# A change to a kernel

A Trainium2 kernel in Tile. Each change is traced through the code before it is run; then its result is given, and at the end why.

## The inputs

From the reference program:

~~~python
kernel_name = 'mk_macaron_d2_jaxref_r8_47e290'
~~~

The reference program's inputs, by name, type and shape:

~~~text
L0_attn_x: float32 [2, 1024, 128]
L0_attn_W_qkv: float32 [384, 128]
L0_attn_b_qkv: float32 [384]
L0_ffn_Win: float32 [128, 64]
L0_ffn_bin_: float32 [64]
L0_ffn_W1: float32 [64, 16]
L0_ffn_b1: float32 [64, 16]
L0_ffn_W2: float32 [64, 16]
L0_ffn_b2: float32 [64]
L0_ffn_Wout: float32 [64, 128]
L0_ffn_bout: float32 [128]
L1_attn_Wi_f: float32 [772, 128]
L1_attn_conv_w_f: float32 [512, 1, 4]
L1_attn_conv_b_f: float32 [512]
L1_attn_dt_bias_f: float32 [4]
L1_attn_A_log_f: float32 [4]
L1_attn_D_f: float32 [4]
L1_attn_norm_w_f: float32 [256]
L1_attn_Wo_f: float32 [128, 256]
L1_attn_Wi_b: float32 [772, 128]
L1_attn_conv_w_b: float32 [512, 1, 4]
L1_attn_conv_b_b: float32 [512]
L1_attn_dt_bias_b: float32 [4]
L1_attn_A_log_b: float32 [4]
L1_attn_D_b: float32 [4]
L1_attn_norm_w_b: float32 [256]
L1_attn_Wo_b: float32 [128, 256]
L1_ffn_gate_w: float32 [8, 128]
L1_ffn_w1: float32 [8, 128, 448]
L1_ffn_w2: float32 [8, 448, 128]
L1_ffn_w3: float32 [8, 128, 448]
~~~

## The kernel

This version passes the check below. Parts that the changes do not touch are left out, as marked.

~~~python
import heapq
import math
from contextlib import ExitStack
from itertools import chain
import numpy as np
import concourse.bass as bass
import concourse.tile as tile
from concourse import mybir
F32 = mybir.dt.float32
F32R = mybir.dt.float32r
I32 = mybir.dt.int32
AF = mybir.ActivationFunctionType
ALU = mybir.AluOpType
AX = mybir.AxisListType
PSUM = bass.MemoryType.PSUM
DRAM = bass.MemoryType.DRAM
B, T, D = 2, 1024, 128
NB = T // 128
E, CAP = 8, 320
NSLOT = E * CAP
FBS = (128, 128, 128, 64)
YB = 107
EPS = 1e-5
SCALE = 1.0 / math.sqrt(8.0)
BOUND = 40.0
S1, S2, S3, S4, S5 = (0.0, 1.0), (0.0, 1.0), (0.0, 1.0), (0.0, 1.5), (0.0, 1.0)
LG = (0, 1, 1)
MP = (0, 0)
BB = dict(A="0", C="1", Q="0", T="2", R="2", Z="3", Y="4", M="567", X="567")
BC = dict(A="0", C="15", Q="6", T="0", R="2", Z="3", Y="47")
BD = dict(A="0", C="1", Q="0", T="2", R="2", Z="3", Y="4", M="567", X="567")
BE = dict(A="01", M="234567", X="234567")
def _bc(ap, shape):
    return ap.broadcast_to(shape)
def _drive(main, *others):
    streams = (main,) + others
    heap = [(t, i) for i, (t, _, _) in enumerate(streams)]
    heapq.heapify(heap)
    while heap:
        t, i = heapq.heappop(heap)
        _, c, g = streams[i]
        for d in g:
            heapq.heappush(heap, (t + c * d, i))
            break
        else:
            if i == 0:
                return
class Net:
    def __init__(self, ctx, tc, I, out, stages=6):
        self.tc, self.nc, self.I, self.out, self.stages = tc, tc.nc, I, out, stages
        ec = ctx.enter_context
        pool = lambda st, name, **k: st.enter_context(tc.tile_pool(name=name, bufs=1, reuse_waits="tile", **k))
        self.cst = ec(tc.tile_pool(name="cst", bufs=1))
        self.sm = ec(tc.tile_pool(name="sm", bufs=2))
        self.dr = ec(tc.tile_pool(name="dr", bufs=1, space=DRAM))
        self.wp = pool(ctx, "wp")
        k4 = pool(ctx, "k4")
        A = ExitStack()
        self.big = pool(A, "att")
        with ExitStack() as S:
            self.ps, self.k4 = pool(S, "psA", space=PSUM), pool(S, "k4A")
            self.phase(13, False, A="012", B="34567")
            self.setup()
            if stages > 1:
                self.attw()
            self.run(self.start(0))
            if stages == 1:
                self.run(self.start(1))
        self.k4 = k4
        if stages > 1:
            self.md = self.big2 = pool(A, "att2")
            with ExitStack() as S:
                self.ps = pool(S, "psB", space=PSUM)
                self.phase(7, True, A="0", B="0")
                self.prep(0, 0)
                self.guard(0)
                self.attn(0, self.start(1))
                self.prep(1, 0)
                self.guard(1)
                self.attn(1, self.early())
        A.close()
        P = ExitStack()
        self.ps = pool(P, "psC", space=PSUM)
        self.phase(7, False, A="0", B="1", M="4567", X="23")
        self.big, self.mw, self.md = pool(ctx, "rest"), pool(ctx, "mw"), pool(ctx, "mdB")
        if stages > 3:
            self.moew()
        self.lnact = True
        pre = self.moe_pre if stages > 3 else None
        if stages < 6:
            if stages > 2:
                self.run(self.ffn0(1, pre))
            self.tail()
            P.close()
            return
        banks = lambda **k: setattr(self, "banks", k)
        g1 = self.ffn0(1, pre)
        _drive((S1[0], S1[1], self.moe(0)), (0, 1, g1))
        self.run(g1)
        banks(**BB)
        self.lgpool = LG[0]
        self.mambaw()
        self.mulpool = MP[0]
        m0, m1 = self.mamba(0, pre), self.mamba(1, pre)
        _drive((S2[0], S2[1], self.moe(1)), (0, 1, m0))
        banks(**BC)
        self.lgpool = LG[1]
        _drive((0, 1, m0), (S3[0], S3[1], m1))
        banks(**BD)
        self.lgpool = LG[2]
        f0, f1 = (chain(self.moe(b), self.gather(b), self.store(b)) for b in range(B))
        _drive((0, 1, m1), (S4[0], S4[1], f0))
        banks(**BE)
        _drive((0, 1, f1), (S5[0], S5[1], f0))
        P.close()
    def tail(self):
        self.banks = BB
        if self.stages > 3:
            self.run(chain(self.moe(0), self.moe(1)))
        if self.stages > 4:
            self.mambaw()
        for b in range(B):
            if self.stages > 4:
                self.run(self.mamba(b))
            elif self.stages > 3:
                self.run(self.gather(b))
            self.run(self.store(b))
    def store(self, b):
        for i in range(NB):
            self.nc.sync.dma_start(self.out[b, i * 128 : (i + 1) * 128, :], self.x[b][:, i, :])
            yield 0.2
    def early(self):
        if self.stages > 2:
            yield from self.ffn0(0, self.moe_pre if self.stages > 3 else None)
    def phase(self, nt4, shadow, **banks):
        self.nt4, self.shadow, self.banks, self.turn = nt4, shadow, banks, {}
        self.lnact = self.mulpool = self.lgpool = False
    @staticmethod
    def run(gen):
        for _ in gen:
            pass
    def start(self, b):
        yield from self.ffn0(b)
        if self.stages > 1:
            yield from self.qkv(b)
    def pt(self, tag, shape, name):
        q = self.banks[tag]
        k = self.turn[q] = self.turn.get(q, -1) + 1
        return self.ps.tile(shape, F32, name=name, tag="p" + q[k % len(q)], bufs=1)
    def pA(self, shape, name):
        return self.pt("A", shape, name)
    def pB(self, shape, name):
        return self.pt("B", shape, name)
    def t4(self, shape, name, dt=F32):
        return self.k4.tile(shape, dt, name=name, tag="t4", bufs=self.nt4)
    def t1(self, shape, name, bufs, dt=F32, tag=None):
        return self.md.tile(shape, dt, name=name, tag=tag or name, bufs=bufs)
    def ts(self, shape, name, dt=F32):
        n = math.prod(shape[1:])
        tag = "ts1" if n == 1 else "ts16" if n <= 16 else "ts"
        return self.sm.tile(shape, dt, name=name, tag=tag, bufs={"ts1": 16, "ts16": 20, "ts": 18}[tag])
    def ctile(self, name, shape, dt=F32):
        return self.cst.tile(shape, dt, name=name, tag=name)
    def cload(self, name, q=None, pool=None):
        ap = self.I[name]
        t = (pool or self.cst).tile(list(ap.shape), F32, name="c_" + name, tag="c_" + name)
        (q or self.nc.sync).dma_start(t, ap)
        return t
    def setup(self):
        nc, I = self.nc, self.I
        self.x, self.rt, self.lnout, self.lnh, self.ms, self.xc, self.cnt, self.sc = [], {}, {}, {}, {}, {}, {}, {}
        for b in range(B):
            t = self.ctile(f"x{b}", [128, NB, D])
            for n in range(2):
                nc.sync.dma_start(
                    t[:, n * 4 : n * 4 + 4, :], I["x"][b, n * 512 : (n + 1) * 512].rearrange("(i p) d -> p i d", p=128)
                )
            self.x.append(t)
        c = self.cload("consts", nc.scalar)
        self.ident = c[:, 0:128]
# ... lines 181 to 191 left out
        fpk = self.wp.tile([128, 4, D], F32, name="fpk", tag="W2")
# ... lines 193 to 201 left out
        self.V = self.wp.tile([128, 8, D], F32, name="V", tag="W4")
# ... lines 203 to 222 left out
        self.Xd = [self.dr.tile([NSLOT, D], F32, name=f"Xd{b}", tag=f"Xd{b}") for b in range(B)]
        self.Yd = [self.dr.tile([NSLOT, D], F32, name=f"Yd{b}", tag=f"Yd{b}") for b in range(B)]
# ... lines 225 to 230 left out
        self.gate = self.cload("gate", nc.scalar)
    def mambaw(self):
        nc, I = self.nc, self.I
        self.wz = self.wp.tile([128, 512], F32, name="wz", tag="W2")
        nc.sync.dma_start(self.wz, I["wz"])
        nc.gpsimd.tensor_scalar(self.wz, self.wz, 0.5, 0.0, ALU.mult, ALU.add)
        self.wx = self.wp.tile([128, 2, 4, 128], F32, name="wx", tag="W4")
# ... lines 238 to 248 left out
        hb = self.mw.tile([128, 2, 8], F32, name="hb", tag="hb")
        nc.sync.dma_start(hb, I["headp"].partition_broadcast(128))
        self.dtb = hb[:, 0, :]
        self.Abc = self.mw.tile([128, 8], F32, name="Abc", tag="Abc")
# ... lines 253 to 255 left out
        self.Dg = self.mw.tile([128, 4, 128], F32, name="Dg", tag="Dg")
        for j in range(4):
            nc.gpsimd.tensor_scalar(self.Dg[:, j, :], self.ident, dc[:, j : j + 1], 0.0, ALU.mult, ALU.add)
        kr = self.mw.tile([128, 256], F32R, name="kr", tag="kr")
        kc = self.t4([128, 256], "kc")
        nc.sync.dma_start(kc, I["kmask"])
        nc.vector.tensor_copy(kr, kc)
        self.Kr = (kr[:, 0:128], kr[:, 128:256])
    def ln(self, b, h):
        nc = self.nc
        x = self.x[b]
        if self.lnh.get(b) is None:
            small = lambda name, w, n: self.sm.tile([128, NB] + w, F32, name=name, tag=name, bufs=n)
            self.lnh[b] = small("st", [6], 2), small("mv", [2], 3), small("ve", [], 3), small("rs", [], 3), small("nm", [], 3)
            self.lnout[b] = self.t4([128, NB, D], "xn"), self.t4([128, T], "xT")
            st, mv, ve, rs, nm = self.lnh[b]
        else:
            st, mv, ve, rs, nm = self.lnh[b]
            self.lnh[b] = None
        xn, xT = self.lnout[b]
        q = slice(h * 4, h * 4 + 4)
        for i in range(h * 4, h * 4 + 4):
            nc.vector.bn_stats(st[:, i, :], x[:, i, :])
            nc.vector.bn_aggr(mv[:, i, :], st[:, i, :])
        nc.vector.tensor_scalar(ve[:, q], mv[:, q, 1], EPS, None, ALU.add)
        nc.gpsimd.tensor_tensor(rs[:, q], ve[:, q], self.nhalf[:, q], ALU.pow)
        nc.vector.scalar_tensor_tensor(nm[:, q], mv[:, q, 0], -1.0, rs[:, q], ALU.mult, ALU.mult)
        for i in range(h * 4, h * 4 + 4):
            if not self.shadow and (i % 2 or self.lnact):
                nc.scalar.activation(xn[:, i, :], x[:, i, :], AF.Identity, bias=nm[:, i : i + 1], scale=rs[:, i : i + 1])
            else:
                nc.vector.tensor_scalar(xn[:, i, :], x[:, i, :], rs[:, i : i + 1], nm[:, i : i + 1], ALU.mult, ALU.add)
        pt = self.pA([128, 512], "pt")
        for i in range(4):
            nc.tensor.transpose(pt[:, i * 128 : (i + 1) * 128], xn[:, h * 4 + i, :], self.ident)
        (nc.scalar.copy if h == 0 and not self.shadow else nc.vector.tensor_copy)(xT[:, h * 512 : (h + 1) * 512], pt)
    def proj(self, w, xT, n, ps=None):
        if ps is None:
            ps = self.pB([128, 512], "proj")
        self.nc.tensor.matmul(ps, w, xT[:, n * 512 : (n + 1) * 512], start=True, stop=True)
        return ps
    def ffn0(self, b, then=None):
        nc = self.nc
        fb = self.fbias[1 if self.shadow else 0]
        for n in range(2):
            self.ln(b, n)
            xs = self.x[b][:, n * 4 : n * 4 + 4, :]
            nc.gpsimd.tensor_tensor(xs, xs, _bc(fb.unsqueeze(1), [128, 4, D]), ALU.add)
            yield 3.0
        xn, xT = self.lnout[b]
        x = self.x[b].rearrange("p i d -> p (i d)")
        for n in range(2):
            ps = self.proj(self.win2, xT, n)
            sg = self.t4([128, 2, 512], "sg")
            s2 = sg[:, 0]
            if self.shadow:
                nc.vector.tensor_scalar(s2, ps, self.bin2, None, ALU.add)
                g = sg[:, 1]
                rr = self.t4([128, 2, 512], "rr")
                for j in range(8):
                    rj = rr[:, j % 2]
                    nc.vector.tensor_scalar(rj, s2, self.w1c[:, j : j + 1], self.nb1[:, j : j + 1], ALU.mult, ALU.max)
                    if j == 0:
                        nc.vector.tensor_scalar(g, rj, self.w2c[:, 0:1], None, ALU.mult)
                    else:
                        nc.vector.scalar_tensor_tensor(g, rj, self.w2c[:, j : j + 1], g, ALU.mult, ALU.add)
                po = self.pB([128, 4, D], "po")
                for i in range(4):
                    nc.tensor.matmul(po[:, i, :], g[:, i * 128 : (i + 1) * 128], self.wo2h, start=True, stop=True)
            else:
                nc.scalar.activation(s2, ps, AF.Identity, bias=self.bin2)
                r = []
                for j in range(8):
                    if j % 2 == 0:
                        rr = self.t4([128, 2, 512], "r")
                    w = self.w1c[:, j : j + 1]
                    rj = rr[:, j % 2]
                    if j in self.jmax:
                        nc.vector.tensor_scalar(rj, s2, w, self.nb1[:, j : j + 1], ALU.mult, ALU.max)
                    else:
                        nc.scalar.activation(rj, s2, AF.Relu, bias=self.b1c[:, j : j + 1], scale=w)
                    r.append(rj)
                po = self.pB([128, 4, D], "po")
                for i in range(4):
                    for j in range(8):
                        nc.tensor.matmul(
                            po[:, i, :], r[j][:, i * 128 : (i + 1) * 128], self.V[:, j, :], start=(j == 0), stop=(j == 7)
                        )
            xs = x[:, n * 512 : (n + 1) * 512]
            nc.vector.tensor_add(xs, xs, po.rearrange("p i d -> p (i d)"))
            yield 8.0
            if then:
                yield from then(b, n)
    def attw(self):
        nc = self.nc
        self.wqkv = self.cload("wqkv", nc.scalar, self.big)
        self.bqk = self.cload("bqk", nc.scalar, self.big)
        self.bv = self.big.tile([128, D], F32, name="bv", tag="bv")
        nc.scalar.dma_start(self.bv, self.I["bv"].partition_broadcast(128))
        self.cs = self.cload("rope", nc.sync, self.big)
        qk = self.big.tile([128, 3, T], F32R, name="qk", tag="qk")
        self.qS, self.kst = [qk[:, 0, :], qk[:, 1, :]], qk[:, 2, :]
        nc.gpsimd.memset(qk[:, 0:2, :].bitcast(F32), 0.0)
        nc.gpsimd.memset(qk[:, 2, :].bitcast(F32), 1.0)
        self.vaug = [self.big.tile([128, NB, 168], F32, name=f"va{b}", tag=f"va{b}") for b in range(B)]
        for va in self.vaug:
            nc.gpsimd.memset(va, 0.0)
            nc.vector.memset(va[:, :, 0:144].rearrange("p k (h c) -> p k h c", c=9)[:, :, :, 8:9], 1.0)
        self.shift = [self.dr.tile([32, T], F32, name=f"shift{b}", tag=f"shift{b}") for b in range(B)]
        row = self.t4([32, T], "row")
        nc.vector.memset(row, 0.0)
        for b in range(B):
            nc.sync.dma_start(self.shift[b], row)
        self.split = [[] for _ in range(B)]
        self.flag()
    def flag(self):
        nc = self.nc
        sq = self.t4([128, 2, 128], "sq")
        wq = self.wqkv[:, 0:4, :].rearrange("p (a c) m -> p a c m", c=2)[:, :, 0, :]
        nc.vector.tensor_mul(sq, wq, wq)
# ... lines 376 to 386 left out
        fl = self.sm.tile([1, 1], I32, name="fl", tag="fl", bufs=1)
        nc.vector.tensor_scalar(fl, bm, (BOUND / (SCALE * (D + 1))) ** 2, None, ALU.is_gt)
        self.rv = nc.values_load(fl[0:1, 0:1], min_val=0, max_val=1)
    def qkv(self, b):
# ... lines 391 to 394 left out
        xn, xT = self.lnout[b]
        for t in range(2):
# ... lines 397 to 406 left out
            hi, lo = (self.big.tile([128, T], F32R, name="hl", tag="hl", bufs=8) for _ in range(2))
# ... lines 408 to 426 left out
    def guard(self, b):
        nc, tc = self.nc, self.tc
        with tc.If(self.rv > 0):
            if True:
                q, k = (self.t4([128, T], "rot") for _ in range(2))
                for r, (hi, lo) in zip((q, k), self.split[b]):
                    nc.vector.tensor_add(r, hi, lo)
                mxq = self.t1([128, 16, NB], "mxq", 1)
                qm = self.t4([128, T], "qm")
                for h in range(16):
                    nc.vector.tensor_scalar(qm, q, self.headm[:, h : h + 1], None, ALU.mult)
                    for i in range(NB):
                        mh = self.ts([128, 2], "mh")
                        for n in range(2):
                            ps = self.proj(qm[:, i * 128 : (i + 1) * 128], k, n)
                            nc.vector.tensor_reduce(mh[:, n : n + 1], ps, AX.X, ALU.max)
                        nc.vector.tensor_max(mxq[:, h, i : i + 1], mh[:, 0:1], mh[:, 1:2])
                pm = self.pA([128, 128], "pm")
                nc.tensor.transpose(pm, mxq.rearrange("p h i -> p (h i)"), self.ident)
                sh = self.t1([128, 128], "sh", 1)
                nc.vector.tensor_scalar(sh, pm, -1.0, None, ALU.mult)
                shh = self.t1([128, 128], "shh", 1, F32R)
                shl = self.t1([128, 128], "shl", 1, F32R)
                nc.vector.tensor_copy(shh, sh)
                nc.vector.tensor_sub(shl, sh, shh.bitcast(F32))
                for h in range(16):
                    for t, s in enumerate((shh, shl)):
                        nc.sync.dma_start(
                            self.shift[b][2 * h + t, :].rearrange("(i q) -> i q", q=128),
                            s.bitcast(F32)[h * NB : (h + 1) * NB, :],
                        )
    def prep(self, b, hg):
        nc = self.nc
        qhl, khl = self.split[b]
        qS, kst = self.qS[hg % 2], self.kst
        src = slice(hg * 32, hg * 32 + 32)
        for t, (iq, ik) in enumerate(((0, 0), (0, 1), (1, 0))):
            dst = slice(t * 32, t * 32 + 32)
            nc.sync.dma_start(kst.bitcast(F32)[dst, :], khl[ik][src, :])
            nc.sync.dma_start(qS.bitcast(F32)[dst, :], qhl[iq][src, :])
        kS = self.big2.tile([128, 4, T], F32R, name="kS", tag="kS", bufs=2)
        for h in range(4):
            nc.gpsimd.tensor_scalar(kS[:, h, :], kst.bitcast(F32), self.hsel[:, h : h + 1], 1.0, ALU.mult, ALU.mult)
        self.ready = qS, kS
    def shifts(self, b, hg):
        self.nc.sync.dma_start(self.ready[0].bitcast(F32)[96:104, :], self.shift[b][hg * 8 : hg * 8 + 8, :])
        return self.ready
    def attn(self, b, side):
        nc, tc = self.nc, self.tc
        va = self.vaug[b]
        S = {0: self.shifts(b, 0)}
        U = [(hg, n, kb) for hg in range(4) for n in range(2) for kb in range(NB)]
        P, av = {}, {}
        def scores(u):
            hg, n, kb = U[u]
            qS, kS = S[hg]
            P[u] = self.big2.tile([128, 4, 512], F32, name="P", tag="P", bufs=2)
            for pr in range(2):
                sc = self.ps.tile([128, 2, 512], F32, name="sc", tag="p2", bufs=3)
# ... lines 486 to 494 left out
        def values(u):
            hg, n, kb = U[u]
            if kb == 0:
                av[hg, n] = self.ps.tile([128, 512], F32, name="av", tag="av", bufs=1)
# ... lines 499 to 513 left out
        def finish(u):
            hg, n, kb = U[u]
            avs = av.pop((hg, n))
            pT = self.ps.tile([128, 2, 512], F32, name="pT", tag="p2", bufs=3)
# ... lines 518 to 520 left out
            rin = self.sm.tile([128, 4, 4, 1], F32, name="rin", tag="rin", bufs=2)
# ... lines 522 to 526 left out
        p0 = tc.cur_priority
        with tc.manual_schedule(engines={mybir.EngineType.PE, mybir.EngineType.Activation}):
            for u in range(len(U) + 2):
                if u < len(U):
# ... lines 531 to 534 left out
                    scores(u)
                if 0 <= u - 1 < len(U):
                    values(u - 1)
                if u >= 2 and U[u - 2][2] == NB - 1:
                    finish(u - 2)
        with tc.high_priority(offset=tc.cur_priority - p0):
            self.run(side)
    def moew(self):
        nc = self.nc
        self.w13h, self.w13l = [], []
        self.w2 = self.big.tile([128, E, 4, D], F32, name="w2", tag="w2")
        nc.sync.dma_start(self.w2[:, :, 0:3, :], self.I["w2a"])
        for q in range(2):
            nc.sync.dma_start(self.w2[64 * q : 64 * q + 64, q::2, 3, :], self.I["w2b"][:, q::2])
        for e in range(E):
            t = self.big.tile([128, 2, 896], F32R, name="w13", tag=f"w13{e}")
            h, l = t[:, 0], t[:, 1]
            for k, (c0, c1) in enumerate(((0, 256), (256, 512), (512, 704), (704, 896))):
                raw = self.t1([128, c1 - c0], "raw", 6, tag="u")
                nc.sync.dma_start(raw, self.I["w13"][:, e, c0:c1])
                hk, lk = h[:, c0:c1], l[:, c0:c1]
                nc.scalar.activation(hk, raw, AF.Copy, scale=0.5 if k % 2 == 0 else 1.0)
                if k % 2 == 0:
                    nc.vector.scalar_tensor_tensor(lk, raw, 0.5, hk.bitcast(F32), ALU.mult, ALU.subtract)
                else:
                    nc.vector.tensor_sub(lk, raw, hk.bitcast(F32))
            self.w13h.append(h), self.w13l.append(l)
    def route(self, b, h):
        nc = self.nc
        xT = self.lnout[b][1]
        sh3 = [128, 4, E]
        pl = self.pA(sh3, "pl")
        for i in range(4):
            c = h * 4 + i
            nc.tensor.matmul(pl[:, i, :], xT[:, c * 128 : (c + 1) * 128], self.gate, start=True, stop=True)
        st = lambda name, shape=sh3, dt=F32: self.ts(shape, name, dt)
        mx = st("lmx", [128, 4, 1])
        nc.vector.tensor_reduce(mx, pl, AX.X, ALU.max)
        lg = st("lg")
        nc.vector.tensor_tensor(lg, pl, _bc(mx, sh3), ALU.subtract)
        ex = st("ex")
        nc.scalar.activation(ex, lg, AF.Exp)
        sme = st("sme", [128, 4, 1])
        nc.vector.tensor_reduce(sme, ex, AX.X, ALU.add)
        nc.vector.reciprocal(sme, sme)
        p = st("p")
        nc.vector.tensor_tensor(p, ex, _bc(sme, sh3), ALU.mult)
        desc = self.desc.rearrange("p (i e) -> p i e", e=E)
        ohs, ms = [], []
        cur = p
        for k in range(2):
            m = st(f"m{k}", [128, 4, 1])
            nc.vector.tensor_reduce(m, cur, AX.X, ALU.max)
            eq = st(f"eq{k}")
            nc.vector.tensor_tensor(eq, cur, _bc(m, sh3), ALU.is_equal)
            nc.vector.tensor_mul(eq, eq, desc)
            mm = st(f"mm{k}", [128, 4, 1])
            nc.vector.tensor_reduce(mm, eq, AX.X, ALU.max)
            oh = st(f"oh{k}")
            nc.vector.tensor_tensor(oh, eq, _bc(mm, sh3), ALU.is_equal)
            ohs.append(oh), ms.append(m)
            if k == 0:
                cur = st("p2")
                nc.vector.scalar_tensor_tensor(cur, oh, -2.0, p, ALU.mult, ALU.add)
        small = lambda name, w, dt=F32, n=2: self.sm.tile([128] + w, dt, name=name, tag=name, bufs=n)
        if h == 0:
            self.rt[b] = small("ix", [2, NB], I32), small("ixg", [2, NB], I32), small("wk", [2, NB])
            self.cnt[b] = small("cnt", [E, 4])
        ix, ixg, wk = self.rt[b]
        M = st("M", [128, E, 4])
        nc.vector.tensor_add(M.rearrange("p e i -> p i e"), ohs[0], ohs[1])
        Mf = M.rearrange("p e i -> p (e i)")
        inc = self.cnt[b] if h == 0 else st("inc", [128, E, 4])
        nc.vector.tensor_tensor_scan(inc.rearrange("p e i -> p (e i)"), self.scanm, Mf, 0.0, ALU.mult, ALU.add)
        pp = self.pA([128, E * 4], "pp")
        nc.tensor.matmul(pp, self.Um1, Mf, start=True, stop=False)
        if h == 1:
            tot = st("tot", [128, E, 4])
            nc.vector.tensor_tensor(tot, inc, _bc(self.cnt[b][:, :, 3:4], [128, E, 4]), ALU.add)
            inc = tot
        nc.tensor.matmul(pp, self.ones, inc.rearrange("p e i -> p (e i)"), start=False, stop=True)
        big = st("big", [128, E * 4])
        nc.vector.tensor_scalar(big, pp, CAP + 0.5, 1e6, ALU.is_gt, ALU.mult)
        v = st("v", [128, E * 4])
        nc.vector.tensor_add(v, pp, self.soff)
        nc.vector.tensor_add(v, v, big)
        vv = v.rearrange("p (e i) -> p i e", i=4)
        q = slice(h * 4, h * 4 + 4)
        d = st("d", [128, 2, 4])
        for k in range(2):
            t = st(f"t{k}")
            nc.vector.tensor_mul(t, ohs[k], vv)
            nc.vector.tensor_reduce(d[:, k], t, AX.X, ALU.add)
        nc.vector.tensor_copy(ix[:, :, q], d)
        dg = st("dg", [128, 2, 4])
        nc.vector.tensor_scalar(dg, d, float(NSLOT - 1), None, ALU.min)
        nc.vector.tensor_copy(ixg[:, :, q], dg)
        nc.vector.tensor_scalar(d, d, float(NSLOT), 0.5, ALU.is_lt, ALU.mult)
        for k in range(2):
            nc.vector.tensor_mul(wk[:, k, q], d[:, k], ms[k].rearrange("p i o -> p (i o)"))
    def moe_pre(self, b, h):
        nc, tc = self.nc, self.tc
        self.ln(b, h)
        yield 3.0
        self.route(b, h)
        yield 4.0
        xn = self.lnout[b][0]
        ix = self.rt[b][0]
        if h == 0:
            self.sc[b] = []
        for i in range(h * 4, h * 4 + 4):
            for k in range(2):
                ins = nc.gpsimd.indirect_dma_start(
                    out=self.Xd[b],
                    out_offset=bass.IndirectOffsetOnAxis(ap=ix[:, k, i : i + 1], axis=0),
                    in_=xn[:, i, :],
                    in_offset=None,
                    bounds_check=NSLOT - 1,
                    oob_is_err=False,
                )
                for q in self.sc[b]:
                    tc.declare_no_dep(ins.ins, q.ins, reason="the rows of a scatter are disjoint")
                self.sc[b].append(ins)
            yield 2.2
    def moe(self, b):
# ... lines 660 to 662 left out
        def mm(ps, e, c0, n=128):
            w = slice(c0, c0 + n)
            wh, wl, (xh, xl) = self.w13h[e], self.w13l[e], xs[e]
            nc.tensor.matmul(ps, wh[:, w], xh, start=True, stop=False)
            nc.tensor.matmul(ps, wh[:, w], xl, start=False, stop=False)
            nc.tensor.matmul(ps, wl[:, w], xh, start=False, stop=True)
        def gated(p1, p3, tag, bufs, pool):
            th = self.t1([128, CAP], "th", 2)
            nc.scalar.activation(th, p1, AF.Tanh)
            u = self.t1([128, CAP], tag, bufs)
            nc.vector.scalar_tensor_tensor(u, th, 1.0, p3, ALU.add, ALU.mult)
            if pool:
                h1 = self.t1([128, CAP], "h1", 1)
                nc.scalar.copy(h1, p1)
                nc.gpsimd.tensor_mul(u, u, h1)
            else:
                nc.vector.tensor_mul(u, u, p1)
            return u
        def block(e, f):
            p1, p3 = self.pt("M", [128, CAP], "ph1"), self.pt("M", [128, CAP], "ph3")
            mm(p1, e, (0, 128, 512)[f])
            mm(p3, e, (256, 384, 704)[f])
            gs.setdefault(e, []).append(gated(p1, p3, "u", 6, f == 1 and self.mulpool))
        def tail(e):
            p1, p3 = self.pt("M", [128, CAP], "ph1"), self.pt("M", [128, CAP], "ph3")
            for p, c0 in ((p1, 640), (p3, 832)):
                mm(p, e + 1, c0 - 64)
                mm(p[0:64, :], e, c0, 64)
            gs[e, "t"] = gated(p1, p3, "ut", 2, False)
# ... lines 692 to 716 left out
        yield 4.0
    def gather(self, b, blocks=range(NB)):
        nc = self.nc
        Yd = self.Yd[b]
        ix, ixg, wk = self.rt[b]
        for i in blocks:
            for k in range(2):
                yg = self.t1([128, D], "yg", 3)
                nc.gpsimd.indirect_dma_start(
                    out=yg,
                    out_offset=None,
                    in_=Yd,
                    in_offset=bass.IndirectOffsetOnAxis(ap=ixg[:, k, i : i + 1], axis=0),
                    bounds_check=NSLOT - 1,
                    oob_is_err=False,
                )
                xi = self.x[b][:, i, :]
                nc.vector.scalar_tensor_tensor(xi, yg, wk[:, k, i : i + 1], xi, ALU.mult, ALU.add)
            yield 2.2
# ... lines 736 to 751 left out
    def yout(self, b, e, gs):
        nc = self.nc
        Yd = self.Yd[b]
        py = self.pt("X", [YB, 3, D], "py")
        for j in range(3):
            s0 = min(j * YB, CAP - YB)
            sl = slice(s0, s0 + YB)
            for f in range(3):
                nc.tensor.matmul(py[:, j, :], gs[e][f][:, sl], self.w2[:, e, f, :], start=(f == 0), stop=False)
            r0 = 64 * (e % 2)
            nc.tensor.matmul(
                py[:, j, :],
                gs[e - e % 2, "t"][r0 : r0 + 64, sl],
                self.w2[r0 : r0 + 64, e, 3, :],
                start=False,
                stop=True,
                tile_position=(r0, 0),
            )
        y = self.t1([YB, 3, D], "y", 2)
        nc.scalar.copy(y, py)
        r0 = e * CAP
        nc.sync.dma_start(Yd[r0 : r0 + 2 * YB, :].rearrange("(j p) d -> p j d", p=YB), y[:, 0:2, :])
        nc.sync.dma_start(Yd[r0 + 2 * YB : r0 + CAP, :], y[3 * YB - CAP :, 2, :])
    def conv(self, d, qt, xT):
        nc = self.nc
        W = T // 4
        cc = self.t4([128, 4, W], "cc")
        t0 = qt * W
        edge = qt == (0 if d == 0 else 3)
        w0, wn = (t0, W) if edge else (t0 - 3 if d == 0 else t0, W + 3)
        o0 = t0 - w0
        for j in range(4):
            ps = self.pt("C", [128, wn], "pcv")
            nc.tensor.matmul(ps, self.wx[:, d, j, :], xT[:, w0 : w0 + wn], start=True, stop=True)
            c = cc[:, j, :]
            cw = self.convw[:, d, j]
            nc.scalar.activation(c, ps[:, o0 : o0 + W], AF.Identity, bias=self.convb[:, d, j], scale=cw[:, 3:4])
            for k in range(3):
                s = 3 - k
                if not edge:
                    o, i_ = c, ps[:, 3 - s : 3 - s + W] if d == 0 else ps[:, s : s + W]
                elif d == 0:
                    o, i_ = c[:, s:], ps[:, : W - s]
                else:
                    o, i_ = c[:, : W - s], ps[:, s:W]
                nc.vector.scalar_tensor_tensor(o, i_, cw[:, k : k + 1], o, ALU.mult, ALU.add)
            if j % 2:
                th = self.t1([128, 2, W], "cth", 1)
                c = cc[:, j - 1 : j + 1, :]
                nc.scalar.activation(th, c, AF.Tanh)
                nc.vector.scalar_tensor_tensor(c, th, 1.0, c, ALU.add, ALU.mult)
        return cc
    def steps(self, b, n):
        nc, sm = self.nc, self.sm
        xT = self.lnout[b][1]
        sh = [128, NB, 8]
        mt = lambda name, shape, dt=F32: sm.tile(shape, dt, name=name, tag=name, bufs=2)
        if self.ms.get(b) is None:
            self.ms[b] = mt("dt", sh), mt("dAs", [128, NB, 2, 8]), mt("ee", [128, 3, 2, NB, 4])
        dt, dAs, ee = self.ms[b]
        if True:
            hh = [128, 4, 8]
            dA, dAr = self.ts(hh, "dA"), self.ts(hh, "dAr", F32R)
            k = slice(n * 4, n * 4 + 4)
            pd = self.pA(hh, "pd")
            for i in range(4):
                c = n * 4 + i
                nc.tensor.matmul(pd[:, i, :], xT[:, c * 128 : (c + 1) * 128], self.wdt, start=True, stop=True)
            v = self.ts(hh, "dv")
            nc.vector.tensor_tensor(v, pd, _bc(self.dtb.unsqueeze(1), hh), ALU.add)
            a = self.ts(hh, "da")
            nc.vector.scalar_tensor_tensor(a, v, -1.0, v, ALU.mult, ALU.max)
            e = self.ts(hh, "de")
            nc.scalar.activation(e, a, AF.Exp, scale=-1.0)
            z = self.ts(hh, "dz")
            nc.vector.tensor_scalar(z, e, 2.0, None, ALU.add)
            nc.vector.reciprocal(z, z)
            nc.vector.tensor_mul(z, z, e)
            w = self.ts(hh, "dw")
            nc.vector.tensor_mul(w, z, z)
            q = self.ts(hh, "dq")
            nc.vector.tensor_scalar(q, w, 2.0 / 15.0, None, ALU.mult)
            for m in (13, 11, 9, 7, 5, 3):
                nc.vector.scalar_tensor_tensor(q, q, 2.0 / m, w, ALU.add, ALU.mult)
            nc.vector.scalar_tensor_tensor(q, q, 2.0, z, ALU.add, ALU.mult)
            nc.vector.scalar_tensor_tensor(dt[:, k], v, 0.0, q, ALU.max, ALU.add)
            nc.vector.tensor_tensor(dA, dt[:, k], _bc(self.Abc.unsqueeze(1), hh), ALU.mult)
            nc.vector.tensor_copy(dAr, dA)
            nc.gpsimd.tensor_copy(dAs[:, k, 0, :], dAr.bitcast(F32))
            nc.vector.tensor_sub(dAs[:, k, 1, :], dA, dAr.bitcast(F32))
            pc = self.pA([128, 3, 2, 4, 4], "pc")
            for d in range(2):
                r = dA[:, :, 4 * d : 4 * d + 4]
                nc.tensor.matmul(pc[:, 0, d], self.Ule if d == 0 else self.Lge, r, start=True, stop=True)
                nc.tensor.matmul(pc[:, 1, d], self.Kr[d].bitcast(F32), r, start=True, stop=True)
                nc.tensor.matmul(pc[:, 2, d], self.ones, r, start=True, stop=True)
            for j in range(3):
                nc.scalar.activation(ee[:, j, :, k, :], pc[:, j], AF.Exp)
            for d in range(2):
                nc.vector.tensor_mul(ee[:, 1, d, k], ee[:, 1, d, k], dt[:, k, 4 * d : 4 * d + 4])
    def mamba_head(self, b, h):
        yield from self.gather(b, range(h * 4 + 3, h * 4 - 1, -1))
        self.ln(b, h)
        yield 3.0
        self.steps(b, h)
        yield 3.0
    def mamba(self, b, then=None):
        nc = self.nc
        self.ms[b] = None
        yield from self.mamba_head(b, 1)
        xT = self.lnout[b][1]
        dt, dAs, ee = self.ms[b]
        xc = [{}, {}]
        s4 = [128, 4, 64]
        H = [None, None]
        A, Bs = {}, {}
        def ch(i, d):
            return i if d == 0 else NB - 1 - i
        def part_a(i, d):
            ci = ch(i, d)
            x0, x1, Bc, Cc = (xc[d][ci // 2][:, j, (ci % 2) * 128 : (ci % 2 + 1) * 128] for j in range(4))
            pt = self.pt("Q", [128, 512], "ptm")
            for j, s in enumerate((x0, x1, Bc)):
                nc.tensor.transpose(pt[:, j * 128 : (j + 1) * 128], s, self.ident)
            nc.tensor.matmul(pt[:, 384:512], Bc, Cc, start=True, stop=True)
            xb = self.t1([128, 384], "xb", 3)
            nc.scalar.copy(xb, pt[:, 0:384])
            msk = self.Ule if d == 0 else self.Lge
            Gm = self.t1([128, 1, 128], "Gm", 2)
            nc.vector.tensor_mul(Gm[:, 0, :], pt[:, 384:512], msk)
            rds, four = [], [128, 4, 128]
            for q in range(2):
                rd = self.t1(four, "rd", 3, F32R)
                a = dAs[:, ci, q, 4 * d : 4 * d + 4]
                nc.gpsimd.tensor_tensor(rd, _bc(msk.unsqueeze(1), four), _bc(a.unsqueeze(2), four), ALU.mult)
                rds.append(rd)
            pD = self.pt("R", [128, 512], "pD")
            for q in range(2):
                nc.tensor.matmul(pD, self.Kr[d], rds[q].rearrange("p h t -> p (h t)"), start=(q == 0), stop=(q == 1))
            L = self.t1([128, 4, 128], "L", 3)
# ... lines 892 to 901 left out
        def part_b(i, d):
            ci = ch(i, d)
            L, xb, xdt, xde, x0, x1, Cc = A.pop((i, d))
            fl = lambda t: t.rearrange("p h c -> p (h c)")
            bch = lambda ap: _bc(ap.unsqueeze(2), s4)
            pz = self.pt("Z", [128, 2, 256], "pzh")
            nc.tensor.matmul(pz[:, 0], xT[:, ci * 128 : (ci + 1) * 128], self.wz[:, d * 256 : (d + 1) * 256], start=True, stop=True)
            zs = self.t1([128, 256], "zs", 2)
            nc.scalar.activation(zs, pz[:, 0], AF.Tanh)
            nc.vector.scalar_tensor_tensor(zs, zs, 1.0, pz[:, 0], ALU.add, ALU.mult)
            py = self.pt("Y", [128, 2, 4, 64], "pym")
            for j, xj in enumerate((x0, x1)):
                nc.tensor.matmul(py[:, 0, 2 * j : 2 * j + 2, :], xj, self.Dg[:, 2 * d + j, :], start=(j == 0), stop=False)
            for h in range(4):
                nc.tensor.matmul(py[:, 0, h, :], L[:, h, :], xdt[:, h, :], start=False, stop=(h == 3))
            y = self.t1(s4, "ym", 3)
            if i > 0:
                nc.tensor.matmul(fl(py[:, 1]), Cc, fl(H[d]), start=True, stop=True)
                nc.vector.tensor_tensor(y, py[:, 1], bch(ee[:, 0, d, ci]), ALU.mult)
                nc.vector.tensor_add(y, y, py[:, 0])
            else:
                nc.scalar.copy(y, py[:, 0])
            if i < NB - 1:
                nc.tensor.matmul(pz[:, 1], xb[:, 256:384], fl(xde), start=True, stop=True)
                Hn = self.t1(s4, f"H{b}", 2)
                if i == 0:
                    nc.vector.tensor_copy(fl(Hn), pz[:, 1])
                else:
                    nc.gpsimd.tensor_tensor(Hn, H[d], bch(ee[:, 2, d, ci]), ALU.mult)
                    nc.vector.tensor_add(fl(Hn), fl(Hn), pz[:, 1])
                H[d] = Hn
            yf = fl(y)
            nc.vector.tensor_mul(yf, yf, zs)
            ss = self.ts([128, 1], "ss")
            nc.scalar.activation(fl(py[:, 0]), yf, AF.Square, accum_out=ss)
            rs = self.ts([128, 1], "rsm")
            nc.vector.tensor_scalar(ss, ss, 4.0 / 256.0, 4.0 * EPS, ALU.mult, ALU.add)
            nc.gpsimd.tensor_tensor(rs, ss, self.nhalf[:, 0:1], ALU.pow)
            Bs[i, d] = yf, rs
        def part_c(i, d):
            ci = ch(i, d)
            yf, rs = Bs.pop((i, d))
            pT = self.pt("T", [128, 3, 128], "pTm")
            for j in range(2):
                nc.tensor.transpose(pT[:, j, :], yf[:, j * 128 : (j + 1) * 128], self.ident)
            yT = self.t1([128, 2, 128], "yT", 2)
            nc.scalar.copy(yT, pT[:, 0:2, :])
            for j in range(2):
                nc.tensor.matmul(pT[:, 2, :], yT[:, j, :], self.wo[:, d, j, :], start=(j == 0), stop=(j == 1))
            xi = self.x[b][:, ci, :]
            nc.vector.scalar_tensor_tensor(xi, pT[:, 2, :], rs, xi, ALU.mult, ALU.add)
        S = [(i, d) for d in (1, 0) for i in range(NB)]
        def cv(k):
            i, d = S[k]
            q = ch(i, d) // 2
            xc[d][q] = self.conv(d, q, xT)
        cv(0)
        yield 5.0
        for k in range(len(S) + 2):
            if 0 <= k - 2:
                part_c(*S[k - 2])
                yield 1.0
                i, d = S[k - 2]
                if d == 0 and i % 4 == 3 and then:
                    yield from then(b, i // 4)
            if 0 <= k - 1 < len(S):
                part_b(*S[k - 1])
                yield 2.0
            if k < len(S):
                part_a(*S[k])
                yield 2.0
            if k == 1:
                yield from self.mamba_head(b, 0)
            if k % 2 == 1 and k + 1 < len(S):
                cv(k + 1)
                yield 5.0
# ... lines 978 to 995 left out
def _rope():
    f = np.float32
    freqs = (f(1.0) / np.power(f(10000.0), np.arange(0, 8, 2, dtype=f) / f(8))).astype(f)
    ang = (np.arange(T, dtype=f)[:, None] * freqs[None, :]).astype(f)
    cos, sin = np.cos(ang).astype(f), np.sin(ang).astype(f)
    ch = np.arange(128)
    i = (ch % 8) // 2
    c = cos[:, i].T
    s = sin[:, i].T * np.where(ch % 2 == 0, f(-1), f(1))[:, None]
    return np.stack([c, s], 1).astype(f)
def _arrays(inp):
    g = {k: np.asarray(v) for k, v in inp.items()}
    A = {}
# ... lines 1009 to 1028 left out
    W, bb = g["L0_attn_W_qkv"], g["L0_attn_b_qkv"]
# ... lines 1030 to 1056 left out
def build(nc, arrays, stages=6):
    I = {
        k: nc.dram_tensor(f"in_{k}_dram", v.shape, mybir.dt.from_np(v.dtype), kind="ExternalInput").ap()
        for k, v in arrays.items()
    }
    out = nc.dram_tensor("out_0_dram", (B, T, D), F32, kind="ExternalOutput").ap()
    with tile.TileContext(nc, schedule_with_timeline_sim=True) as tc, ExitStack() as ctx:
        Net(ctx, tc, I, out, stages)
def kernel(**inputs):
    import concourse.bacc as bacc
    from concourse.bass_utils import run_bass_kernel_spmd
    A = _arrays(inputs)
    nc = bacc.Bacc("TRN2", target_bir_lowering=False, num_devices=1)
    build(nc, A)
    r = run_bass_kernel_spmd(nc, [{f"in_{k}_dram": v for k, v in A.items()}], core_ids=[0])
    return r.results[0]["out_0_dram"]
~~~

## The check

Each version is built for the chip and then run in the instruction-level simulator with its race detector on. The run must end, and the outputs must be finite and agree with the reference within bounds. A version can fail by a data race, a semaphore race, a deadlock, NaN or inf, wrong values, a read of memory that it has not written, or a refusal by the build. The simulator fills memory that was never written with NaN and refuses most reads of bytes that still belong to an earlier tile. Tile gives a tile its slot at its first write; tiles of one tag take their slots in the order in which the code first writes them, while other ready work may be reordered; a deadlock over slots is found when the kernel is built.

## Change 1, to the kernel above

~~~diff
--- before.py
+++ after.py
@@ -26,6 +26,8 @@
 S1, S2, S3, S4, S5 = (0.0, 1.0), (0.0, 1.0), (0.0, 1.0), (0.0, 1.5), (0.0, 1.0)
 LG = (0, 1, 1)
 MP = (0, 0)
+Y = (3.0, 3.0, 3.0)
+SLOTS = dict(t="6", r="01", sg="23", xnt="4", xTt="5", xn1="5", xnp="6", xT0="4", xT1="5", xn0="6", cc0="01", cc1="23")
 BB = dict(A="0", C="1", Q="0", T="2", R="2", Z="3", Y="4", M="567", X="567")
 BC = dict(A="0", C="15", Q="6", T="0", R="2", Z="3", Y="47")
 BD = dict(A="0", C="1", Q="0", T="2", R="2", Z="3", Y="4", M="567", X="567")
@@ -59,7 +61,7 @@
         self.big = pool(A, "att")
         with ExitStack() as S:
             self.ps, self.k4 = pool(S, "psA", space=PSUM), pool(S, "k4A")
-            self.phase(13, False, A="012", B="34567")
+            self.phase(dict(t="0123456789abc"), False, A="012", B="34567")
             self.setup()
             if stages > 1:
                 self.attw()
@@ -71,7 +73,7 @@
             self.md = self.big2 = pool(A, "att2")
             with ExitStack() as S:
                 self.ps = pool(S, "psB", space=PSUM)
-                self.phase(7, True, A="0", B="0")
+                self.phase(dict(t="0123456"), True, A="0", B="0")
                 self.prep(0, 0)
                 self.guard(0)
                 self.attn(0, self.start(1))
@@ -81,7 +83,7 @@
         A.close()
         P = ExitStack()
         self.ps = pool(P, "psC", space=PSUM)
-        self.phase(7, False, A="0", B="1", M="4567", X="23")
+        self.phase(SLOTS, False, A="0", B="1", M="4567", X="23")
         self.big, self.mw, self.md = pool(ctx, "rest"), pool(ctx, "mw"), pool(ctx, "mdB")
         if stages > 3:
             self.moew()
@@ -132,8 +134,8 @@
     def early(self):
         if self.stages > 2:
             yield from self.ffn0(0, self.moe_pre if self.stages > 3 else None)
-    def phase(self, nt4, shadow, **banks):
-        self.nt4, self.shadow, self.banks, self.turn = nt4, shadow, banks, {}
+    def phase(self, slots, shadow, **banks):
+        self.slots, self.shadow, self.banks, self.turn = slots, shadow, banks, {}
         self.lnact = self.mulpool = self.lgpool = False
     @staticmethod
     def run(gen):
@@ -151,14 +153,16 @@
         return self.pt("A", shape, name)
     def pB(self, shape, name):
         return self.pt("B", shape, name)
-    def t4(self, shape, name, dt=F32):
-        return self.k4.tile(shape, dt, name=name, tag="t4", bufs=self.nt4)
+    def t4(self, shape, name, role="t"):
+        q = self.slots.get(role, self.slots["t"])
+        k = self.turn["s" + q] = self.turn.get("s" + q, -1) + 1
+        return self.k4.tile(shape, F32, name=name, tag="s" + q[k % len(q)], bufs=1)
     def t1(self, shape, name, bufs, dt=F32, tag=None):
         return self.md.tile(shape, dt, name=name, tag=tag or name, bufs=bufs)
-    def ts(self, shape, name, dt=F32):
+    def ts(self, shape, name, b=0, dt=F32):
         n = math.prod(shape[1:])
-        tag = "ts1" if n == 1 else "ts16" if n <= 16 else "ts"
-        return self.sm.tile(shape, dt, name=name, tag=tag, bufs={"ts1": 16, "ts16": 20, "ts": 18}[tag])
+        tag, bufs = ("ts1", 8) if n == 1 else ("ts16", 10) if n <= 16 else ("ts", 14)
+        return self.sm.tile(shape, dt, name=name, tag=f"{tag}{b}", bufs=bufs)
     def ctile(self, name, shape, dt=F32):
         return self.cst.tile(shape, dt, name=name, tag=name)
     def cload(self, name, q=None, pool=None):
@@ -261,13 +265,14 @@
         nc.sync.dma_start(kc, I["kmask"])
         nc.vector.tensor_copy(kr, kc)
         self.Kr = (kr[:, 0:128], kr[:, 128:256])
-    def ln(self, b, h):
+    def ln(self, b, h, kind="t", half=False):
         nc = self.nc
         x = self.x[b]
         if self.lnh.get(b) is None:
             small = lambda name, w, n: self.sm.tile([128, NB] + w, F32, name=name, tag=name, bufs=n)
             self.lnh[b] = small("st", [6], 2), small("mv", [2], 3), small("ve", [], 3), small("rs", [], 3), small("nm", [], 3)
-            self.lnout[b] = self.t4([128, NB, D], "xn"), self.t4([128, T], "xT")
+            xT = None if half else self.t4([128, T], "xT", "xT" + kind)
+            self.lnout[b] = self.t4([128, NB, D], "xn", "xn" + kind), xT
             st, mv, ve, rs, nm = self.lnh[b]
         else:
             st, mv, ve, rs, nm = self.lnh[b]
@@ -288,7 +293,11 @@
         pt = self.pA([128, 512], "pt")
         for i in range(4):
             nc.tensor.transpose(pt[:, i * 128 : (i + 1) * 128], xn[:, h * 4 + i, :], self.ident)
-        (nc.scalar.copy if h == 0 and not self.shadow else nc.vector.tensor_copy)(xT[:, h * 512 : (h + 1) * 512], pt)
+        if half:
+            xT = self.lnout[b, h] = self.sm.tile([128, 512], F32, name="xTh", tag="xTh", bufs=1)
+        else:
+            xT = xT[:, h * 512 : (h + 1) * 512]
+        (nc.scalar.copy if h == 0 and not self.shadow else nc.vector.tensor_copy)(xT, pt)
     def proj(self, w, xT, n, ps=None):
         if ps is None:
             ps = self.pB([128, 512], "proj")
@@ -306,7 +315,7 @@
         x = self.x[b].rearrange("p i d -> p (i d)")
         for n in range(2):
             ps = self.proj(self.win2, xT, n)
-            sg = self.t4([128, 2, 512], "sg")
+            sg = self.t4([128, 2, 512], "sg", "sg")
             s2 = sg[:, 0]
             if self.shadow:
                 nc.vector.tensor_scalar(s2, ps, self.bin2, None, ALU.add)
@@ -324,22 +333,23 @@
                     nc.tensor.matmul(po[:, i, :], g[:, i * 128 : (i + 1) * 128], self.wo2h, start=True, stop=True)
             else:
                 nc.scalar.activation(s2, ps, AF.Identity, bias=self.bin2)
-                r = []
+                po = self.pB([128, 4, D], "po")
                 for j in range(8):
                     if j % 2 == 0:
-                        rr = self.t4([128, 2, 512], "r")
+                        rr = self.t4([128, 2, 512], "r", "r")
                     w = self.w1c[:, j : j + 1]
                     rj = rr[:, j % 2]
                     if j in self.jmax:
                         nc.vector.tensor_scalar(rj, s2, w, self.nb1[:, j : j + 1], ALU.mult, ALU.max)
                     else:
                         nc.scalar.activation(rj, s2, AF.Relu, bias=self.b1c[:, j : j + 1], scale=w)
-                    r.append(rj)
-                po = self.pB([128, 4, D], "po")
-                for i in range(4):
-                    for j in range(8):
+                    for i in range(4):
                         nc.tensor.matmul(
-                            po[:, i, :], r[j][:, i * 128 : (i + 1) * 128], self.V[:, j, :], start=(j == 0), stop=(j == 7)
+                            po[:, i, :],
+                            rj[:, i * 128 : (i + 1) * 128],
+                            self.V[:, j, :],
+                            start=(j == 0 and i == 0),
+                            stop=(j == 7 and i == 3),
                         )
             xs = x[:, n * 512 : (n + 1) * 512]
             nc.vector.tensor_add(xs, xs, po.rearrange("p i d -> p (i d)"))
@@ -561,13 +571,12 @@
             self.w13h.append(h), self.w13l.append(l)
     def route(self, b, h):
         nc = self.nc
-        xT = self.lnout[b][1]
+        xT = self.lnout[b, h]
         sh3 = [128, 4, E]
         pl = self.pA(sh3, "pl")
         for i in range(4):
-            c = h * 4 + i
-            nc.tensor.matmul(pl[:, i, :], xT[:, c * 128 : (c + 1) * 128], self.gate, start=True, stop=True)
-        st = lambda name, shape=sh3, dt=F32: self.ts(shape, name, dt)
+            nc.tensor.matmul(pl[:, i, :], xT[:, i * 128 : (i + 1) * 128], self.gate, start=True, stop=True)
+        st = lambda name, shape=sh3, dt=F32: self.ts(shape, name, b, dt)
         mx = st("lmx", [128, 4, 1])
         nc.vector.tensor_reduce(mx, pl, AX.X, ALU.max)
         lg = st("lg")
@@ -634,7 +643,7 @@
             nc.vector.tensor_mul(wk[:, k, q], d[:, k], ms[k].rearrange("p i o -> p (i o)"))
     def moe_pre(self, b, h):
         nc, tc = self.nc, self.tc
-        self.ln(b, h)
+        self.ln(b, h, "p", True)
         yield 3.0
         self.route(b, h)
         yield 4.0
@@ -772,10 +781,10 @@
         r0 = e * CAP
         nc.sync.dma_start(Yd[r0 : r0 + 2 * YB, :].rearrange("(j p) d -> p j d", p=YB), y[:, 0:2, :])
         nc.sync.dma_start(Yd[r0 + 2 * YB : r0 + CAP, :], y[3 * YB - CAP :, 2, :])
-    def conv(self, d, qt, xT):
+    def conv(self, b, d, qt, xT):
         nc = self.nc
         W = T // 4
-        cc = self.t4([128, 4, W], "cc")
+        cc = self.t4([128, 4, W], "cc", f"cc{b}")
         t0 = qt * W
         edge = qt == (0 if d == 0 else 3)
         w0, wn = (t0, W) if edge else (t0 - 3 if d == 0 else t0, W + 3)
@@ -811,25 +820,25 @@
         dt, dAs, ee = self.ms[b]
         if True:
             hh = [128, 4, 8]
-            dA, dAr = self.ts(hh, "dA"), self.ts(hh, "dAr", F32R)
+            dA, dAr = self.ts(hh, "dA", b), self.ts(hh, "dAr", b, F32R)
             k = slice(n * 4, n * 4 + 4)
             pd = self.pA(hh, "pd")
             for i in range(4):
                 c = n * 4 + i
                 nc.tensor.matmul(pd[:, i, :], xT[:, c * 128 : (c + 1) * 128], self.wdt, start=True, stop=True)
-            v = self.ts(hh, "dv")
+            v = self.ts(hh, "dv", b)
             nc.vector.tensor_tensor(v, pd, _bc(self.dtb.unsqueeze(1), hh), ALU.add)
-            a = self.ts(hh, "da")
+            a = self.ts(hh, "da", b)
             nc.vector.scalar_tensor_tensor(a, v, -1.0, v, ALU.mult, ALU.max)
-            e = self.ts(hh, "de")
+            e = self.ts(hh, "de", b)
             nc.scalar.activation(e, a, AF.Exp, scale=-1.0)
-            z = self.ts(hh, "dz")
+            z = self.ts(hh, "dz", b)
             nc.vector.tensor_scalar(z, e, 2.0, None, ALU.add)
             nc.vector.reciprocal(z, z)
             nc.vector.tensor_mul(z, z, e)
-            w = self.ts(hh, "dw")
+            w = self.ts(hh, "dw", b)
             nc.vector.tensor_mul(w, z, z)
-            q = self.ts(hh, "dq")
+            q = self.ts(hh, "dq", b)
             nc.vector.tensor_scalar(q, w, 2.0 / 15.0, None, ALU.mult)
             for m in (13, 11, 9, 7, 5, 3):
                 nc.vector.scalar_tensor_tensor(q, q, 2.0 / m, w, ALU.add, ALU.mult)
@@ -851,10 +860,11 @@
                 nc.vector.tensor_mul(ee[:, 1, d, k], ee[:, 1, d, k], dt[:, k, 4 * d : 4 * d + 4])
     def mamba_head(self, b, h):
         yield from self.gather(b, range(h * 4 + 3, h * 4 - 1, -1))
-        self.ln(b, h)
-        yield 3.0
+        yield Y[0]
+        self.ln(b, h, str(b))
+        yield Y[1]
         self.steps(b, h)
-        yield 3.0
+        yield Y[2]
     def mamba(self, b, then=None):
         nc = self.nc
         self.ms[b] = None
@@ -932,9 +942,9 @@
                 H[d] = Hn
             yf = fl(y)
             nc.vector.tensor_mul(yf, yf, zs)
-            ss = self.ts([128, 1], "ss")
+            ss = self.ts([128, 1], "ss", b)
             nc.scalar.activation(fl(py[:, 0]), yf, AF.Square, accum_out=ss)
-            rs = self.ts([128, 1], "rsm")
+            rs = self.ts([128, 1], "rsm", b)
             nc.vector.tensor_scalar(ss, ss, 4.0 / 256.0, 4.0 * EPS, ALU.mult, ALU.add)
             nc.gpsimd.tensor_tensor(rs, ss, self.nhalf[:, 0:1], ALU.pow)
             Bs[i, d] = yf, rs
@@ -954,7 +964,7 @@
         def cv(k):
             i, d = S[k]
             q = ch(i, d) // 2
-            xc[d][q] = self.conv(d, q, xT)
+            xc[d][q] = self.conv(b, d, q, xT)
         cv(0)
         yield 5.0
         for k in range(len(S) + 2):
~~~

### Trace

1. The hunks in order.
- Constants: adds `Y` and `SLOTS`, a map from role to slot digits.
- `phase` calls: slot counts 13 and 7 become strings of 13 and 7 digits; the psC phase gets `SLOTS`.
- `phase`: stores `self.slots`.
- `t4`: one tag with many bufs becomes tags `"s" + digit` with `bufs=1`, rotated by `self.turn["s"+q]`.
- `ts`: tags per batch, with bufs 8, 10 and 14.
- `ln`: takes `kind` and `half`; roles `"xT"+kind` and `"xn"+kind`; half mode writes a `[128,512]` tile `xTh`, bufs=1, in `sm`.
- `ffn0`: roles `sg` and `r`; `po` is taken earlier; the matmul loops swap; one start and one stop per bank.
- `route`: reads `self.lnout[b, h]` with local columns.
- `moe_pre`: `ln(b, h, "p", True)`.
- `conv`: gets `b` and role `cc{b}`.
- `steps` and `part_b`: `ts` gets `b`.
- `mamba_head`: `ln(b, h, str(b))` and yields from `Y`.

2. Does the new `ts` signature break a caller? `self.ts(hh, "dAr", b, F32R)` passes the dtype fourth, `st` passes `b, dt`, and the guard's `self.ts([128, 2], "mh")` uses defaults. The printed callers agree with it. The printed `t4` callers pass no dtype either. Calls in left-out lines are not judged.

3. Does the swapped `ffn0` loop accumulate correctly? `po` is `[128,4,128]` fp32, 2048 bytes, one bank. The matmul with j=0, i=0 has `start=True`; the PSUM page of the Trainium skill says that this clears the bits of the whole 2 KiB bank on the quadrants written, here all four.
- j=0, i=1: no start, bits of columns 128..255 clear, so it overwrites.
- j=0, i=3: the same for columns 384..511.
- j=4, i=2: its bits are set, so it adds.
- j=7, i=3: the last one, `stop=True`.
PE writes land in issue order, and no second group opens in that bank, because `po` owns its tag until `nc.vector.tensor_add(xs, xs, po...)`. The sums are right.

4. In psC, `B="1"`, so `ps` and `po` share tag `p1`. Can `po` wait on something behind itself? `ps` is read only by `nc.scalar.activation(s2, ps, ...)`. The first `po` write needs `rj`, which needs `s2`. `ps` is therefore free by then. `r="01"` rotates two slots over four `rr` tiles; each is now consumed by its own eight matmuls before the slot comes round again, so the earlier `po` also closes that.

5. Does `route` find its data? `ln(b,h,"p",True)` sets `self.lnout[b,h]` to `xTh` and writes it from `pt`. `route` takes columns `i*128` for i 0..3, matching the 512-column half. `ffn0` holds its own `xT` locally before `then` replaces `self.lnout[b]`, and `mamba` does the same. The full-tile consumers never see the None.

6. Now the psC slots, by role. `ffn0`: xT in slot 5, xn in 4, sg in 2 and 3, r in 0 and 1. `moe_pre`: xn in 6. Mamba batch 0: `xT0="4"`, `xn0="6"`, cc in 0 and 1. Mamba batch 1: `xT1="5"` and `xn1="5"`, cc in 2 and 3. Batch 1 has both the normalized tile and its transpose on tag `s5`, with `bufs=1`. Can they share?

7. If xn died before xT was first written, they could. Lifetimes for b=1:
- `mamba_head(1, 1)` calls `ln(1, 1, "1")`; `self.lnh[1]` is None after the paired calls of `moe_pre`, so xT and xn are created. `xn[:, 4..7, :]` is written, which gives xn slot `s5`.
- `nc.tensor.transpose(pt..., xn[:, h*4+i, :], self.ident)` reads them into `pt`.
- `nc.vector.tensor_copy(xT, pt)` for columns 512..1023 is the first write of xT, so it asks for `s5`.
- Later, at `if k == 1: yield from self.mamba_head(b, 0)`, `ln(1, 0, "1")` takes the else branch, keeps `xn, xT = self.lnout[b]`, writes `xn[:, 0..3, :]` and transposes them.
Thus xn is accessed again after the first write of xT, and xT after that. The two lifetimes overlap by construction.

8. Could reordering free xn first, by hoisting the `ln(1, 0)` writes and transposes ahead of the xT copy? Their inputs are x blocks 0..3 after the gathers, and they do not need xT. The transposes need `pt`, from `self.pA`. In the phase where m1 runs, `banks(**BC)` has `A="0"`, so every `pt`, `pd`, `pc` is tag `p0` with `bufs=1`. The `pt` of h=1 already holds `p0`, and it is released only when its reader, the copy into xT, has run. The `pt` of h=0 is first written later on the same tag.

9. The cycle: copy into xT (h=1) waits for `s5`, held by xn; xn's release waits for the transposes of h=0; these wait for `p0`, held by `pt` (h=1); that release waits for the copy into xT (h=1). `T="0"` in `BC` only adds more tiles to `p0`. Switching to `BD` does not help: A is `"0"` there too. No choice of ready work breaks this, and the values of `_drive` or `Y` cannot either, since the order within m1 is fixed.

10. Does batch 0 have the same trouble? xT0 is in 4 and xn0 in 6, different tags. `xnp="6"` is first written by `moe_pre` at part_c index 11, after both halves of xn0 are done. That one is free of the cycle.

11. `xTh` with `bufs=1` is shared by both batches. Suppose m1's `ln` fell in m0's yield between `ln` and `route`: m1's copy would wait for m0's `pl` matmuls, which wait for m1's `pt` on `p0`. Whether the streams meet so depends on yields in the left-out lines of `moe`. This remains only possible.

12. Space: slots remain seven tiles of 4096 bytes in psC, `xTh` adds 2048 bytes, and the `ts` tiles are small. Growth is small.

13. Weighing: the `ffn0` accumulation and the renamed xT reads close. The `s5` sharing for batch 1 closes a wait cycle through `p0` on every schedule, and slot deadlocks appear while the kernel is built, before any value is computed. The `xTh` meeting ranks second. The forecast is a deadlock over slots at `ln(1, 1, "1")`.

Verdict before the run: it deadlocks (chance of passing: 3 in 100).

### Result

The version deadlocked.

~~~text
DeadlockException: Deadlock detected!
Tile pTm_7592 (needed by I-7593, InstMatmult from kernel.py::956) is waiting for a slot of tag 'p0' of pool 'psC' (bufs=1); all of that tag's slots are held by pt_7586.
Tile xT_7569 (needed by I-7591, InstTensorCopy from kernel.py::300) is waiting for a slot of tag 's5' of pool 'k4' (bufs=1); all of that tag's slots are held by xn_7570.
If the tiles on a line above must be live at the same time, raise bufs= for their tag or give some of them another tag.
  line 1080, in kernel: build(nc, A)
  line 1073, in build: with tile.TileContext(nc, schedule_with_timeline_sim=True) as tc, ExitStack() as ctx:
~~~

## Trying a fix

Steps 6 to 9 found it: xT_7569 waits for s5, held by xn_7570, and pTm_7592 waits for p0, held by pt_7586. The entry xn1="5" set it off. A repair needs another slot; the cc1 pair has one free until cv(2).

~~~diff
--- before.py
+++ after.py
@@ -28,5 +28,5 @@
 MP = (0, 0)
 Y = (3.0, 3.0, 3.0)
-SLOTS = dict(t="6", r="01", sg="23", xnt="4", xTt="5", xn1="5", xnp="6", xT0="4", xT1="5", xn0="6", cc0="01", cc1="23")
+SLOTS = dict(t="6", r="01", sg="23", xnt="4", xTt="5", xn1="23", xnp="6", xT0="4", xT1="5", xn0="6", cc0="01", cc1="23")
 BB = dict(A="0", C="1", Q="0", T="2", R="2", Z="3", Y="4", M="567", X="567")
 BC = dict(A="0", C="15", Q="6", T="0", R="2", Z="3", Y="47")
~~~

xn1 and cc1 share one turn counter: xn takes one slot, cv(0) the other, and cv(2) takes xn's slot only after mamba_head(b, 0) has read it in code order. xT1 then owns s5. No space is added. The remaining risk is xnp on s6, if moe_pre of both batches overlap, or a slot user in left-out lines. The lead of m0 over m1 probably prevents the first. Chance of passing: 77 in 100.

The patched version passed the check.

The run confirms that moving `xn1` off `s5` is enough for the whole build to be ordered and its outputs accepted; it was not run on a chip. The patch cures the fault for the check and keeps every other role of `SLOTS`. It gives up some freedom: `cv(2)` of batch 1 now waits for the last transposes of `xn`. That the lead of m0 keeps the two `moe_pre` tiles on `s6` apart was a guess, resting partly on the left-out lines of `moe`.

## Why change 1 failed

The deciding rule comes from the code and the message: two tiles that are live together cannot share one single-buffered tag, and here `mamba_head(b, 0)` returns to `xn` after `xT` has been written. pTm_7592, likely from batch 0's `part_c`, stands in the same `p0` queue ahead of the `pt` for h=0. In the earlier passing kernel both tiles used tag `t4` with seven buffers.

On a chip. The build stops while the instructions are being ordered, so no program exists and nothing reaches a chip.

The trace in hindsight. Steps 7 to 9 decided it, and they hold: overlapping lifetimes on `s5`, the held `pt` on `p0`, and the closed cycle. Step 9 leaves out pTm_7592; step 9 does say that `T="0"` adds tiles to that tag, so the ring is unchanged. Step 11's doubt, two batches meeting on `xTh` with `bufs=1`, rested on yields in left-out lines. The patched version keeps that tile and its interleaving code and builds, so no such deadlock arises there. The reordered `ffn0` accumulation of steps 3 and 4 and the renamed transpose reads of step 5 also stand in the patched version, whose outputs were accepted.

To carry over. When a shared multi-buffer tag is split into named single-buffer slots, list each tile's first write and last access, including a second half filled by a later call. Two tiles on one slot must not overlap, above all when the copy between them also holds a single PSUM slot that the later access needs.
